# A change to a kernel

A Trainium2 kernel in raw Bass. Each change is traced through the code before it is run; then its result is given, and at the end why.

## The inputs

The reference program's inputs, by name, type and shape:

~~~text
L0_attn_x: float32 [8, 256, 128]
L0_attn_Wz: float32 [128, 128]
L0_attn_bz: float32 [128]
L0_attn_Wh: float32 [128, 128]
L0_attn_bh: float32 [128]
L0_ffn_Wqkv: float32 [6, 128, 3072]
L0_ffn_q_scale: float32 [6, 64]
L0_ffn_k_scale: float32 [6, 64]
L0_ffn_Wo: float32 [6, 1024, 128]
L0_ffn_ln_g: float32 [6, 128]
L0_ffn_ln_b: float32 [6, 128]
L0_ffn_W1: float32 [6, 128, 682]
L0_ffn_b1: float32 [6, 682]
L0_ffn_W2: float32 [6, 341, 128]
L0_ffn_b2: float32 [6, 128]
L1_attn_Wqa: float32 [128, 64]
L1_attn_Wqb: float32 [64, 128]
L1_attn_Wkva: float32 [128, 32]
L1_attn_Wkvb: float32 [32, 64]
L1_attn_Wout: float32 [128, 128]
L1_attn_bout: float32 [128]
L1_ffn_W1: float32 [8, 128, 512]
L1_ffn_b1: float32 [8, 512]
L1_ffn_W2: float32 [8, 512, 128]
L1_ffn_b2: float32 [8, 128]
L1_ffn_Wg: float32 [128, 8]
L1_ffn_bg: float32 [8]
~~~

## The kernel

This version passes the check below. Parts that the changes do not touch are left out, as marked.

~~~python
import math
from contextlib import ExitStack
import numpy as np
import concourse.bass as bass
from concourse import mybir
from concourse.bass import ds
F32 = mybir.dt.float32
BF16 = mybir.dt.bfloat16
I32 = mybir.dt.int32
U32 = mybir.dt.uint32
ALU = mybir.AluOpType
ACT = mybir.ActivationFunctionType
AX = mybir.AxisListType
P = 128
D = 128
NB, SEQ = 8, 256
# ... lines 17 to 34 left out
TILES = NB * NT
NSLOT = 2
ROWN = D + 4
REGION = TILES
NTL = NSLOT * TILES + NE - 1
PAD_TILES = NTL - NSLOT * TILES + 1
NROWS = (NE * REGION + PAD_TILES) * P
NBUF = 5
TG = 4
NGR = TILES // TG
GW = TG * P
# ... lines 46 to 56 left out
for _name, _n in (("later", P), ("ones", P), ("region", NE * NT), ("same", NE * NT), ("dest", NSLOT * TILES * 2),
                  ("tile", NTL), ("fill", TILES)):
# ... lines 59 to 61 left out
class Signal:
    def __init__(self, sem, per=1, credit=0):
        self.sem, self.per, self.credit = sem, per, credit
    def after(self, n, k=None):
        return (n + self.credit) * self.per + (self.per if k is None else k) if self.per > 1 else n + self.credit + 1
    def start(self, eng):
        if self.credit:
            eng.sem_inc(self.sem, self.credit * self.per)
# ... lines 70 to 76 left out
def mixed_kernel(nc, A, out):
    with ExitStack() as ctx:
        def sb(name, shape, dt=F32):
            return ctx.enter_context(nc.sbuf_tensor(name, shape, dt))
        def sig(name, per=1, credit=0):
            return Signal(ctx.enter_context(nc.semaphore(name)), per, credit)
# ... lines 83 to 168 left out
        wst, wmv = sb("wst", [P, TILES, 6]), sb("wmv", [P, TILES, 2])
        wve, wy = sb("wve", [P, TILES]), sb("wy", [P, TILES])
# ... lines 171 to 175 left out
        dix, dixf = sb("dix", [P, NT, 8], U32), sb("dixf", [P, NSLOT, NT])
# ... lines 177 to 180 left out
        acc = sb("acc", [P, NB * SEQ])
# ... lines 182 to 185 left out
        parts = late[:, 0:NSLOT * TILES * D].rearrange("p (m t d) -> p m t d", m=NSLOT, t=TILES)
# ... lines 187 to 195 left out
        oh = late[:, 32:64].rearrange("p (m t e) -> p m t e", m=NSLOT, t=NT)
        spot = late[:, 64:96].rearrange("p (m t e) -> p m t e", m=NSLOT, t=NT)
        dwx = late[:, 96:128].rearrange("p (m t e) -> p m t e", m=NSLOT, t=NT)
        member, run, cum, place = (late[:, 128 + 16 * k:144 + 16 * k] for k in range(4))
        member_run = late[:, 128:160]
        slot = late[:, 208:212].rearrange("p (m t) -> p m t", m=NSLOT)
        dpx = late[:, 212:216].rearrange("p (m t) -> p m t", m=NSLOT)
        slot_u = [late[:, o:o + 4].bitcast(U32) for o in (216, 220, 232)]
        count = late[:, 224:224 + NE]
        xg = [x[:, :, :, :].rearrange("p m h d -> p (m h d)")[:, 0:NSLOT * NT * ROWN].rearrange("p (m t c) -> p m t c", m=NSLOT, t=NT)
              for x in (t1, t2)] + [wo[:, :, :].rearrange("p c k -> p (c k)")[:, 0:NSLOT * NT * ROWN].rearrange("p (m t c) -> p m t c", m=NSLOT, t=NT)]
# ... lines 207 to 209 left out
        over = late[:, 256:256 + NE * TILES].rearrange("p (e k) -> p e k", e=NE)
        ntile = late[:, 384:384 + NE]
        tend = late[:, 392:392 + NE]
        past = late[:, 400:400 + NTL * NE].rearrange("p (i e) -> p i e", i=NTL)
        tex = late[:, 720:720 + NTL]
        tst = late[:, 760:760 + NTL]
        tex_i = late[:, 800:800 + NTL].bitcast(I32)
        trow_i = late[:, 840:840 + NTL].bitcast(I32)
        blank = cst("blank")
        rows = nc.dram_tensor("rows", (NROWS, ROWN), F32, kind="Internal").ap()
        halves = nc.dram_tensor("halves", (NSLOT * TILES * P + NTL * P, D), F32, kind="Internal").ap()
        xtok = acc[:, :].rearrange("p (t d) -> p t d", d=D)
        ld_const, ld_gru = sig("ld_const"), sig("ld_gru")
        ld_x = [sig(f"ld_x{g}") for g in range(NGR)]
        held = sig("held")
        ld_exp = sig("ld_exp")
        ld_tail, st_out = sig("ld_tail"), sig("st_out")
        cast_done = sig("cast_done")
        zeroed, zeroed_k = sig("zeroed"), sig("zeroed_k")
        x_turned = sig("x_turned")
        ln_in = sig("ln_in", credit=1)
        ln_t1 = sig("ln_t1", credit=1)
        ln_tok = sig("ln_tok", credit=1)
        ln_stats = sig("ln_stats", credit=1)
        ln_st, ln_mv, ln_ve, ln_rs = (sig(x, credit=1) for x in ("ln_st", "ln_mv", "ln_ve", "ln_rs"))
        exp_set = sig("exp_set")
        ln_ng = sig("ln_ng", per=2)
        ln_t2 = sig("ln_t2", credit=1)
        ln_out = sig("ln_out", credit=1)
        w_turn, w_keep, w_norm, w_back, w_out = (sig(x) for x in ("w_turn", "w_keep", "w_norm", "w_back", "w_out"))
        w_mv, w_rs = sig("w_mv", per=2), sig("w_rs", per=2)
        gru_b, gru_scan, gru_res = (sig(x) for x in ("gru_b", "gru_scan", "gru_res"))
        zh_done, z_sig = sig("zh_done", per=2), sig("z_sig", per=2)
        ld_rot = sig("ld_rot", per=16 * 6)
        ld_qkv = [sig(f"ld_qkv{h}", per=16) for h in range(2)]
        ld_wo = [sig(f"ld_wo{h}", per=16) for h in range(2)]
        ld_up, ld_down = sig("ld_up", per=16 * 7), sig("ld_down", per=16 * 3)
        tabs = sig("tabs", credit=1)
        xs_in, xs_part, ln_part = (sig(x) for x in ("xs_in", "xs_part", "ln_part"))
        q_mm, k_mm, v_mm = (sig(x, credit=4) for x in ("q_mm", "k_mm", "v_mm"))
        qt_mm, kt_mm, s_mm = (sig(x, credit=4) for x in ("qt_mm", "kt_mm", "s_mm"))
        pt_mm, o_mm, ot_mm = (sig(x, credit=4) for x in ("pt_mm", "o_mm", "ot_mm"))
        y_mm = sig("y_mm", credit=6)
        q_sq, k_sq, v_ev = (sig(x, credit=2) for x in ("q_sq", "k_sq", "v_ev"))
        qt_ev, kt_ev, p_exp, pt_ev, ot_ev = (sig(x, credit=4) for x in ("qt_ev", "kt_ev", "p_exp", "pt_ev", "ot_ev"))
        q_mul, k_mul = sig("q_mul", credit=2), sig("k_mul", credit=2)
        s_max, p_sum, p_inv, o_norm = (sig(x, credit=4) for x in ("s_max", "p_sum", "p_inv", "o_norm"))
        ss_red, nr = sig("ss_red", credit=4), sig("nr", per=NR_STEPS)
        u_res = sig("u_res", credit=2)
        s_set, s_seed = sig("s_set"), sig("s_seed")
        sq_half, q_add, k_add, q_norm, k_norm = (sig(x, credit=2) for x in ("sq_half", "q_add", "k_add", "q_norm", "k_norm"))
        v_dma = [sig(f"v_dma{j}", per=16 * (10 if j % NT == 0 else 8), credit=1) for j in range(UPB)]
        h_mm, f_mm = sig("h_mm", per=FC), sig("f_mm")
        g_act, h_mul = sig("g_act", per=FC), sig("h_mul", per=FC, credit=2)
        f_res = sig("f_res", credit=NB)
        add_u = sig("add_u")
        cswap = sig("cswap")
        lat_mm, lat_ev, c_pq, c_pk, c_pv = (sig(x, credit=2) for x in ("lat_mm", "lat_ev", "c_pq", "c_pk", "c_pv"))
        c_mq, c_mk, c_cq, c_ck, cv_ev, c_cv = (sig(x, credit=2) for x in ("c_mq", "c_mk", "c_cq", "c_ck", "cv_ev", "c_cv"))
        c_ckm = sig("c_ckm", per=2)
        c_s, c_max, c_exp, c_pt = (sig(x, credit=12) for x in ("c_s", "c_max", "c_exp", "c_pt"))
        c_pta, c_ptd = sig("c_pta", credit=6), sig("c_ptd", credit=6)
        c_vz, c_one = sig("c_vz"), sig("c_one")
        c_o = sig("c_o")
        c_nrm = sig("c_nrm", per=2, credit=2)
        c_y, c_res = sig("c_y"), sig("c_res", credit=3)
        LN_STEPS, ROW_SET, ROWS_END, DIFF, MEMBER, PLACE, GATE_STEPS = 3, 8, 11, 14, 18, 20, 20
        LAST = NB - 2
        def logit_step(g):
            return 1 if g < LAST else ROWS_END + 1
        def row_step(g, n):
            return n + 1 if g + 1 < LAST else n
        TABLE = 12
        W_BANK, B_BANK = (4, 5, 6, 6), (7, 4, 5, 0)
        ld_late = sig("ld_late")
        d_lmm, d_e, d_count = sig("d_lmm", credit=1), sig("d_e"), sig("d_count")
        d_ln, d_ch, d_tab = sig("d_ln", per=LN_STEPS), sig("d_ch", per=GATE_STEPS, credit=1), sig("d_tab")
        g_rs, g_back, g_out = sig("g_rs", per=2), sig("g_back"), sig("g_out")
        xg_set, xg_sent = sig("xg_set", per=2), sig("xg_sent", per=16 * NSLOT * NT)
        d_wT, d_wTev, d_b2 = (sig(x) for x in ("d_wT", "d_wTev", "d_b2"))
        e_row = [sig(f"e_row{k}") for k in range(NBUF)]
        e_sent = [sig(f"e_sent{k}") for k in range(NBUF)]
# ... lines 292 to 298 stand in the diff
                   lat_mm, c_pq, c_pk, c_pv, c_s, c_pt, d_lmm),
            "act": (ln_out, ln_tok, q_sq, k_sq, v_ev, qt_ev, kt_ev, p_exp, pt_ev, ot_ev,
                    cv_ev, lat_ev, c_exp, c_pta),
            "dve": (ln_in, ln_st, ln_mv, ln_stats, q_mul, k_mul, s_max, p_sum, p_inv, o_norm,
                    ss_red, u_res, h_mul, f_res,
                    c_mq, c_mk, c_max, c_ptd, c_nrm, c_res, d_ch),
            "pool": (tabs, ln_ve, ln_rs, sq_half, q_add, k_add, q_norm, k_norm, c_cq, c_ck, c_cv),
            "sp": tuple(v_dma),
        }
        LN_C = DEPTH * NB
        def ln_pair(m):
            return LN_C if isinstance(m, int) and m == LN_C - 1 else m
        def ln_seq(b):
            return LN_C + b if b else LN_C - 1
        def hold(eng):
            eng.sem_inc(held.sem, 1)
        def col(t, a):
            return t[:, a:a + 1]
        def ln_turn_in(pe, i, src, dst):
            pe.wait_ge(ln_tok.sem, ln_tok.after(i - 1))
            for t in range(NT):
                mm = pe.transpose(dst[:, t * P:(t + 1) * P], src[:, t * P:(t + 1) * P], ident)
            mm.then_inc(ln_t1.sem, 1)
        def ln_keep(act, i, src, dst):
            act.wait_ge(ln_t1.sem, ln_t1.after(i))
            act.wait_ge(ln_stats.sem, ln_stats.after(i - 1))
            act.activation(dst, src, ACT.Copy).then_inc(ln_tok.sem, 1)
        def ln_turn_out(pe, i, dst):
            pe.wait_ge(ln_stats.sem, ln_stats.after(i))
            pe.wait_ge(ln_out.sem, ln_out.after(i - 1))
            for t in range(NT):
                mm = pe.transpose(dst[:, t * P:(t + 1) * P], lnx[:, t, :], ident)
            mm.then_inc(ln_t2.sem, 1)
        def ln_moments(dve, i, src):
            dve.wait_ge(ln_tok.sem, ln_tok.after(i))
            for t in range(NT):
                ins = dve.bn_stats(lnst[:, t, :], src[:, t, :])
            ins.then_inc(ln_st.sem, 1)
            dve.wait_ge(ln_st.sem, ln_st.after(i))
            dve.wait_ge(ln_ve.sem, ln_ve.after(i - 1))
            hold(dve)
            for t in range(NT):
                ins = dve.bn_aggr(lnmv[:, t, :], lnst[:, t, :])
            ins.then_inc(ln_mv.sem, 1)
        def ln_rsqrt(pool, i):
            pool.wait_ge(ln_mv.sem, ln_mv.after(i))
            pool.wait_ge(ln_stats.sem, ln_stats.after(i - 1))
            hold(pool)
            pool.tensor_scalar(lnve[:, :], lnmv[:, :, 1], EPS, 1.0, ALU.add, ALU.mult).then_inc(ln_ve.sem, 1)
            pool.wait_ge(ln_ve.sem, ln_ve.after(i))
            pool.tensor_tensor(lny[:, :], lnve[:, :], mhalf[:, 0:NT], ALU.pow).then_inc(ln_rs.sem, 1)
        def ln_normalise(dve, i, src):
            dve.wait_ge(ln_rs.sem, ln_rs.after(i))
            dve.wait_ge(ln_t2.sem, ln_t2.after(i - 1))
            for t in range(NT):
                ins = dve.tensor_scalar(lnx[:, t, :], src[:, t, :], lnmv[:, t, 0:1], lny[:, t:t + 1],
                                        ALU.subtract, ALU.mult)
            ins.then_inc(ln_stats.sem, 1)
        def ln_negate(pool, i):
            pool.wait_ge(ln_rs.sem, ln_rs.after(ln_pair(i)))
            hold(pool)
            pool.tensor_scalar(lnve[:, :], lnmv[:, :, 0], -1.0, 0.0, ALU.mult, ALU.add).then_inc(ln_ng.sem, 1)
            pool.wait_ge(ln_ng.sem, ln_ng.after(i, 1))
            pool.tensor_tensor(lnnb[:, :], lnve[:, :], lny[:, :], ALU.mult).then_inc(ln_ng.sem, 1)
        def ln_scale(act, i):
            act.wait_ge(ln_ng.sem, ln_ng.after(i))
            if isinstance(i, int) and i == NI - 1:
                act.wait_ge(ln_t2.sem, ln_t2.after(ln_seq(0)))
            for t in range(NT):
                ins = act.activation(lnx[:, t, :], lnk[:, t, :], ACT.Identity, bias=lnnb[:, t:t + 1], scale=lny[:, t:t + 1])
            ins.then_inc(ln_stats.sem, 1)
        def seq_cols(b, n=SEQ, off=0):
            return ds(b * SEQ + off, n) if not isinstance(b, int) else slice(b * SEQ + off, b * SEQ + off + n)
        def shifted_copy(pool, dst, b, part, n):
            h = D // 2
            pool.tensor_copy(dst[:, 1:SEQ], uT[:, seq_cols(b, SEQ - 1)]).then_inc(part.sem, 1)
            pool.wait_ge(part.sem, part.after(n))
            hold(pool)
            return pool.tensor_copy(dst[0:h, :], uT[0:h, seq_cols(b)])
        def tokens(s):
            return acc[:, seq_cols(s)].rearrange("p (t d) -> p t d", t=NT)
# ... lines 380 to 461 left out
        def wide_turn(pe, g):
# ... lines 463 to 465 left out
            for t in range(TG):
                mm = pe.transpose(bank[6][:, t * P:(t + 1) * P], xcols(g * TG + t), ident)
            mm.then_inc(w_turn.sem, 1)
        def wide_back(pe, w, g):
            pe.wait_ge(w_norm.sem, w_norm.after(NGR * w + g))
            if w or g:
                pe.wait_ge(w_out.sem, w_out.after(NGR * w + g - 1))
            for t in range(TG):
                mm = pe.transpose(bank[7][:, t * P:(t + 1) * P], wnorm[:, g * TG + t, 0:D], ident)
            mm.then_inc(w_back.sem, 1)
        def wide_out(act, w, g):
            act.wait_ge(w_back.sem, w_back.after(NGR * w + g))
            act.activation(uT[:, g * GW:(g + 1) * GW] if w else xn1[g], bank[7][:, :], ACT.Copy).then_inc(w_out.sem, 1)
        def wide_moments(dve, w, g):
            if w:
                dve.wait_ge(w_keep.sem, w_keep.after(g))
            else:
                dve.wait_ge(ld_x[g].sem, 16 * (2 if g == 0 else 1))
            for t in range(g * TG, (g + 1) * TG):
                ins = dve.bn_stats(wst[:, t, :], xtok[:, t, :])
            ins.then_inc(w_mv.sem, 1)
            dve.wait_ge(w_mv.sem, w_mv.after(NGR * w + g, 1))
            for t in range(g * TG, (g + 1) * TG):
                ins = dve.bn_aggr(wmv[:, t, :], wst[:, t, :])
            ins.then_inc(w_mv.sem, 1)
        def wide_rsqrt(pool, w, g):
            c = slice(g * TG, (g + 1) * TG)
            pool.wait_ge(w_mv.sem, w_mv.after(NGR * w + g))
            pool.tensor_scalar(wve[:, c], wmv[:, c, 1], EPS, 1.0, ALU.add, ALU.mult).then_inc(w_rs.sem, 1)
            pool.wait_ge(w_rs.sem, w_rs.after(NGR * w + g, 1))
            pool.tensor_tensor(wy[:, c], wve[:, c], mhalf[:, 0:TG], ALU.pow).then_inc(w_rs.sem, 1)
        def wide_normalise(dve, w, g):
            dve.wait_ge(w_rs.sem, w_rs.after(NGR * w + g))
            for t in range(g * TG, (g + 1) * TG):
# ... lines 500 to 503 left out
        def source_pe(pe, g):
            if g:
                pe.wait_ge(ld_x[g].sem, 16)
            if g >= 2:
                pe.wait_ge(gru_res.sem, gru_res.after(g - 1))
            for t in range(TG):
                mm = pe.transpose(src_bank[g][:, t * P:(t + 1) * P], xtok[:, TG * g + t, :], ident)
# ... lines 511 to 524 left out
        def keep_act(act, g):
            act.wait_ge(w_turn.sem, w_turn.after(g))
            act.activation(xtok[:, g * TG:(g + 1) * TG, :].rearrange("p t d -> p (t d)"), bank[6][:, :],
                           ACT.Copy).then_inc(w_keep.sem, 1)
        def scan_dve(dve, g):
# ... lines 530 to 535 left out
            for q in range(GW // SEQ):
# ... lines 537 to 541 left out
            dve.tensor_tensor(xT[:, g * GW:(g + 1) * GW], src_bank[g][:, :], hs[g], ALU.add).then_inc(gru_res.sem, 1)
        def gru_pe(pe):
            pe.wait_ge(ld_x[0].sem, 32)
# ... lines 545 to 622 left out
        def gru_pool(pool):
            for g in range(NGR):
# ... lines 625 to 631 left out
            pool.wait_ge(w_out.sem, w_out.after(NGR))
# ... lines 633 to 661 left out
        def layers_pe(pe):
            for i, j, live, has, unit in units(pe):
                if isinstance(i, int) and (i, j) == (0, UPB):
                    pe.wait_ge(gru_res.sem, gru_res.after(NGR - 1))
                    pe.wait_ge(gru_b.sem, gru_b.after(NGR - 1))
                    pe.wait_ge(z_sig.sem, z_sig.after(NGR - 1))
# ... lines 668 to 671 left out
                if isinstance(i, int) and (i, j) == (1, 1):
                    pe.wait_ge(w_keep.sem, w_keep.after(NGR - 1))
                    pe.wait_ge(w_out.sem, w_out.after(2 * NGR - 1))
# ... lines 675 to 787 left out
        def layers_act(act):
# ... lines 789 to 791 left out
            for i, j, live, has, unit in units(act):
# ... lines 793 to 868 left out
                if isinstance(i, int) and (i, j) == (NI, UPB):
                    ln_keep(act, ln_seq(0), first[0], acc[:, 0:SEQ])
# ... lines 871 to 990 left out
        def layers_pool(pool):
            for i, j, live, has, unit in units(pool):
# ... lines 993 to 995 left out
                if isinstance(i, int) and (i, j) == (1, UPB):
                    pool.wait_ge(w_out.sem, w_out.after(2 * NGR - 1))
# ... lines 998 to 1083 left out
        def blank_rows(sp, part):
            n = NROWS // P // BLANKS
            dst = rows.rearrange("(r p) c -> p r c", p=P)[:, part * n:(part + 1) * n, :]
# ... lines 1087 to 1166 left out
        def twin_rows(pool, c, p, again):
            if again:
                pool.wait_ge(xg_sent.sem, xg_sent.after(c - 2))
            pool.tensor_copy(xg[p][:, :, :, D:D + 2],
                             cst("dest").rearrange("p (m t c) -> p m t c", m=NSLOT, t=TILES)[:, :, ds(c * NT, NT), :]).then_inc(xg_set.sem, 1)
# ... lines 1172 to 1196 left out
        def choose_member(dve, g):
# ... lines 1198 to 1204 left out
            link(dve, dve.tensor_copy(dixf[:, :, :].rearrange("p m t -> p t m"), dix[:, :, 0:NSLOT]), g, DIFF + 2)
            link(dve, dve.tensor_tensor(oh, cst("iota").unsqueeze(1).unsqueeze(1).broadcast_to([P, NSLOT, NT, NE]),
                                        dixf[:, :, :].unsqueeze(3).broadcast_to([P, NSLOT, NT, NE]), ALU.is_equal), g, DIFF + 3)
# ... lines 1208 to 1213 left out
        def choose_rows(dve, g, p):
            k = g + 1
            link(dve, dve.tensor_tensor(spot, oh, place.rearrange("p (e t) -> p t e", e=NE).unsqueeze(1).broadcast_to([P, NSLOT, NT, NE]),
# ... lines 1217 to 1223 left out
            link(dve, dve.tensor_tensor(dwx, oh, dpx.unsqueeze(3).broadcast_to([P, NSLOT, NT, NE]), ALU.mult), k, row_step(g, 7))
# ... lines 1225 to 1229 left out
        def send_rows(pool, g, p):
            pool.wait_ge(xg_set.sem, xg_set.after(g))
            pool.wait_ge(d_ch.sem, d_ch.after(g + 1, row_step(g, ROW_SET)))
            for m in range(NSLOT):
                for t in range(NT):
                    k = m * NT + t
                    pool.indirect_dma_start(rows[:, :], bass.IndirectOffsetOnAxis(ap=slot_u[p][:, k:k + 1], axis=0),
                                            xg[p][:, m, t, :], None).then_inc(xg_sent.sem, 16)
        def lat_pe(pe):
# ... lines 1239 to 1376 left out
            for g in range(NGR - 1):
# ... lines 1378 to 1388 left out
        def lat_act(act):
            act.preload_act_table(ACT.Exp)
            for s, par, live in pairs():
                a = s - 1
                for m in range(NQ):
# ... lines 1394 to 1403 left out
                    for r in range(KVH):
# ... lines 1405 to 1419 left out
                        if r == 0 and m == 0 and live(0):
                            ln_keep(act, LN_C + s, bank[0][:, 0:SEQ], acc[:, seq_cols(s)])
# ... lines 1422 to 1437 left out
        def lat_dve(dve):
# ... lines 1439 to 1455 left out
            for s, par, live in pairs():
                a, c = s - 1, s - 2
                for m in range(NQ):
# ... lines 1459 to 1482 left out
                    if m == 1 and live(2):
                        dve.wait_ge(c_y.sem, c_y.after(c))
                        dve.tensor_tensor(acc[:, seq_cols(c)], bank[0][:, 0:SEQ], acc[:, seq_cols(c)], ALU.add).then_inc(c_res.sem, 1)
# ... lines 1486 to 1513 left out
            x = acc[:, seq_cols(NB - 1)]
# ... lines 1515 to 1561 left out
            twin_rows(pool, NB - 1, 2, False)
            send_rows(pool, LAST, LAST % 2)
            send_rows(pool, NB - 1, 2)
        def choose_back(pe, g):
            k = g * TG // NT + TG // NT
            pe.wait_ge(d_ch.sem, d_ch.after(k, row_step(k - 1, ROWS_END)))
            if g == NGR - 1:
                pe.wait_ge(d_wTev.sem, d_wTev.after(g - 1))
            for t in range(TG):
                mm = pe.transpose(bank[W_BANK[g]][0:NE, t * P:(t + 1) * P], wA[:, g * TG + t, :], ident)
            mm.then_inc(d_wT.sem, 1)
        def choose_shift(pe, g):
            pe.wait_ge(d_wTev.sem, d_wTev.after(g))
            if g == NGR - 1:
                pe.wait_ge(c_res.sem, c_res.after(NB - 1))
            for t in range(TG):
                o = (g * TG + t) * P
                mm = pe.matmul(bank[B_BANK[g]][:, t * P:(t + 1) * P], dwT[:, o:o + P], b2e[:, :], start=True, stop=True)
            mm.then_inc(d_b2.sem, 1)
        def gate_pe(pe):
            pe.wait_ge(d_ch.sem, d_ch.after(NB, row_step(NB - 1, ROWS_END)))
            pe.matmul(bank[3][:, 0:NE * NT], cst("ones"), run, start=True, stop=True).then_inc(d_count.sem, 1)
            choose_back(pe, NGR - 1)
            for g in range(2, NGR):
                choose_shift(pe, g)
        def keep_back(act, g):
            act.wait_ge(d_wT.sem, d_wT.after(g))
            act.activation(dwT[:, g * GW:(g + 1) * GW], bank[W_BANK[g]][0:NE, :], ACT.Copy).then_inc(d_wTev.sem, 1)
        def keep_gate(act, g):
            act.wait_ge(g_back.sem, g_back.after(g))
            act.wait_ge(d_lmm.sem, d_lmm.after(g - 1))
            act.activation(xnG, bank[2][:, 0:SEQ], ACT.Copy).then_inc(g_out.sem, 1)
        def gate_exp(act, g):
            act.wait_ge(d_ch.sem, d_ch.after(g, DIFF))
            act.activation(dexp[:, :], ddiff[:, :], ACT.Exp).then_inc(d_e.sem, 1)
        def gate_act(act):
            keep_gate(act, LAST)
            for g in range(NGR - 1):
                keep_back(act, g)
            gate_exp(act, LAST)
            keep_gate(act, NB - 1)
            gate_exp(act, NB - 1)
            keep_back(act, NGR - 1)
        def gate_dve(dve):
            k = 0
            def step(ins):
                nonlocal k
                k += 1
                ins.then_inc(d_tab.sem, 1)
                dve.wait_ge(d_tab.sem, k)
            dve.wait_ge(d_count.sem, d_count.after(NB))
            step(dve.tensor_tensor(count, bank[3][:, 0:NE * NT].rearrange("p (e t) -> p e t", e=NE)[:, :, 0],
                                   cst("region").rearrange("p (e t) -> p e t", e=NE)[:, :, 0], ALU.subtract))
            step(dve.tensor_tensor(over, count.unsqueeze(2).broadcast_to([P, NE, TILES]),
                                   cst("fill").unsqueeze(1).broadcast_to([P, NE, TILES]), ALU.is_gt))
            step(dve.tensor_reduce(ntile, over, AX.X, ALU.add))
            step(dve.tensor_tensor_scan(tend, cst("ones")[:, 0:NE], ntile, 0.0, ALU.mult, ALU.add))
            tile = cst("tile").unsqueeze(2).broadcast_to([P, NTL, NE])
            step(dve.tensor_tensor(past, tile, tend.unsqueeze(1).broadcast_to([P, NTL, NE]), ALU.is_ge))
            step(dve.tensor_reduce(tex, past, AX.X, ALU.add))
            step(dve.tensor_tensor(past, past, ntile.unsqueeze(1).broadcast_to([P, NTL, NE]), ALU.mult))
            step(dve.tensor_reduce(tst, past, AX.X, ALU.add))
            step(dve.tensor_tensor(tst, cst("tile"), tst, ALU.subtract))
            step(dve.scalar_tensor_tensor(out=tst, in0=tex, scalar=float(REGION), in1=tst, op0=ALU.mult, op1=ALU.add))
            step(dve.tensor_scalar(trow_i, tst, float(P), None, ALU.mult))
            step(dve.tensor_scalar(tex_i, tex, float(NE - 1), None, ALU.min))
            for g in range(NGR):
                a = acc[:, g * GW:(g + 1) * GW]
                dve.wait_ge(d_b2.sem, d_b2.after(g))
                dve.tensor_tensor(a, a, bank[B_BANK[g]][:, :], ALU.add).then_inc(d_tab.sem, 1)
        def turns_of(k, i):
            return 16 * (i // NBUF + 1) if k is None else 16 * ((NTL - 1 - k) // NBUF + 1)
        def sorted_sp(sp):
            sp.wait_ge(d_tab.sem, TABLE)
            sp.wait_ge(xg_sent.sem, xg_sent.after(NB - 1))
            for i in range(NTL):
                row = sp.value_load(trow_i[0:1, i:i + 1], min_val=0, max_val=NROWS - P)
                if i >= NBUF:
                    sp.wait_ge(e_idx.sem, i - NBUF + 1)
                    sp.wait_ge(e_y.sem, i - NBUF + 1)
# ... lines 1642 to 1654 stand in the diff
            sp.wait_ge(st_out.sem, 16 * NGR)
        def sorted_pe(pe):
            pe.wait_ge(d_tab.sem, TABLE + NGR)
            for i in range(NTL + 2):
                if i < NTL:
                    pe.wait_ge(e_row[i % NBUF].sem, turns_of(None, i))
                    if i >= 2:
                        pe.wait_ge(e_xT.sem, i - 1)
                    pe.transpose(bank[i % 2][:, 0:P], rowbuf[i % NBUF][:, 0:D], ident).then_inc(e_turn.sem, 1)
                if 1 <= i <= NTL:
                    n = i - 1
                    pe.wait_ge(e_w.sem, 2 * n + 1)
                    pe.wait_ge(e_xT.sem, n + 1)
                    if n >= 2:
                        pe.wait_ge(e_gelu.sem, n - 1)
                    for c in range(EC):
                        mm = pe.matmul(bank[2 + n % 2][:, c * P:(c + 1) * P], wbuf[n % 3][:, c * P:(c + 1) * P], xTe[n % 2],
                                       start=True, stop=True)
                    mm.then_inc(e_up.sem, 1)
                if i >= 2:
                    n = i - 2
                    pe.wait_ge(e_gelu.sem, n + 1)
                    if n >= 2:
                        pe.wait_ge(e_y.sem, n - 1)
                    for c in range(EC):
                        mm = pe.matmul(bank[4 + n % 2][:, 0:P], hbuf[n % 2][:, c * P:(c + 1) * P],
                                       wbuf[n % 3][:, DFF + c * P:DFF + (c + 1) * P], start=(c == 0), stop=(c == EC - 1))
                    mm.then_inc(e_down.sem, 1)
        def sorted_act(act):
            act.preload_act_table(ACT.Gelu)
            for i in range(NTL + 1):
                if i < NTL:
                    act.wait_ge(e_up.sem, i + 1)
                    act.wait_ge(e_w.sem, 2 * i + 2)
                    if i >= 2:
                        act.wait_ge(e_down.sem, i - 1)
                    for c in range(EC):
                        ins = act.activation(hbuf[i % 2][:, c * P:(c + 1) * P], bank[2 + i % 2][:, c * P:(c + 1) * P], ACT.Gelu,
                                             bias=b1buf[i % 3][:, c:c + 1])
                    ins.then_inc(e_gelu.sem, 1)
                if i:
                    n = i - 1
                    act.wait_ge(e_down.sem, n + 1)
                    if n >= NBUF:
                        act.wait_ge(e_sent[n % NBUF].sem, turns_of(None, n - NBUF))
                    act.activation(ybuf[n % NBUF], bank[4 + n % 2][:, 0:P], ACT.Identity,
                                   scale=rowbuf[n % NBUF][:, D + 2:D + 3]).then_inc(e_y.sem, 1)
        def sorted_dve(dve):
            dve.wait_ge(ld_exp.sem, 16 * (NE + 1))
            for i in range(NTL):
                e = dve.value_load(tex_i[0:1, i:i + 1], min_val=0, max_val=NE - 1)
                if i >= 3:
                    dve.wait_ge(e_down.sem, i - 2)
                dve.tensor_copy(wbuf[i % 3], we[:, ds(e, 1), :, :].rearrange("p e m f -> p (e m f)")).then_inc(e_w.sem, 1)
                if i >= 3:
                    dve.wait_ge(e_gelu.sem, i - 2)
                dve.tensor_copy(b1buf[i % 3], b1e[:, ds(e, 1), :].rearrange("p e c -> p (e c)")).then_inc(e_w.sem, 1)
                dve.wait_ge(e_turn.sem, i + 1)
                if i >= 2:
                    dve.wait_ge(e_up.sem, i - 1)
                dve.tensor_copy(xTe[i % 2], bank[i % 2][:, 0:P]).then_inc(e_xT.sem, 1)
                dve.wait_ge(e_row[i % NBUF].sem, turns_of(None, i))
                if i >= NBUF:
                    dve.wait_ge(e_sent[i % NBUF].sem, turns_of(None, i - NBUF))
# ... lines 1719 to 1732 stand in the diff
                pool.wait_ge(e_idx.sem, i + 1)
                pool.indirect_dma_start(halves[:, :], bass.IndirectOffsetOnAxis(ap=yidx[:, i % NBUF:i % NBUF + 1], axis=0),
                                        ybuf[i % NBUF], None).then_inc(e_sent[i % NBUF].sem, 16)
        block = ctx.enter_context(nc.Block())
        @block.sync
        def _(sp):
            for x in credited["sp"]:
                x.start(sp)
            sp.dma_start(const[:, 0:P], A["const"][:, 0:P]).then_inc(ld_x[0].sem, 16)
            for g in range(NGR):
                sp.dma_start(xtok[:, g * TG:(g + 1) * TG, :],
                             A["L0_attn_x"].rearrange("b (t p) d -> p (b t) d", p=P)[:, g * TG:(g + 1) * TG, :]).then_inc(ld_x[g].sem, 16)
            for m, (w, b) in enumerate((("L0_attn_Wz", "L0_attn_bz"), ("L0_attn_Wh", "L0_attn_bh"))):
                sp.dma_start(wzh[:, m, :], A[w]).then_inc(ld_gru.sem, 16)
                sp.dma_start(bzh[:, m:m + 1], A[b].rearrange("(p o) -> p o", o=1), allow_slow_non_contiguous=True).then_inc(ld_gru.sem, 16)
            sp.dma_start(const[:, P:], A["const"][:, P:CONST_N]).then_inc(ld_const.sem, 16)
            load_rot(sp, 0)
            for h in range(2):
                load_qkv(sp, 0, h)
            tail_loads(sp)
            layers_sp(sp)
            sp.wait_ge(y_mm.sem, y_mm.after(DEPTH * NB * 2 - 1))
            sp.dma_start(late_const, A["const"][:, CONST_N:]).then_inc(ld_late.sem, 16)
            sp.dma_start(we[:, :, 0, :], A["L1_ffn_W1"].rearrange("e p f -> p e f")).then_inc(ld_exp.sem, 16)
            for e in range(NE):
                sp.dma_start(we[:, e, 1, :].rearrange("p (c d) -> p c d", c=EC),
                             A["L1_ffn_W2"][e].rearrange("(c p) d -> p c d", p=P)).then_inc(ld_exp.sem, 16)
            sorted_sp(sp)
        @block.gpsimd
        def _(pool):
            for x in credited["pool"]:
                x.start(pool)
            pool.memset(mhalf[:, :], -0.5).then_inc(exp_set.sem, 1)
            pool.memset(vBD[:, 0], 0.0).then_inc(zeroed.sem, 1)
            pool.wait_ge(exp_set.sem, 1)
            gru_pool(pool)
            layers_pool(pool)
            lat_pool(pool)
            sorted_pool(pool)
        @block.scalar
        def _(act):
            for x in credited["act"]:
                x.start(act)
            act.preload_act_table(ACT.Sigmoid)
            act.memzero(kBD[:, :, :, :, :]).then_inc(zeroed_k.sem, 1)
            gru_act(act)
            act.wait_ge(zeroed_k.sem, 2)
            layers_act(act)
            lat_act(act)
            gate_act(act)
            sorted_act(act)
        @block.vector
        def _(dve):
            for x in credited["dve"]:
                x.start(dve)
            dve.memset(lns[:, 0:1], 0.0)
            dve.memset(magic[:, :], MAGIC)
            dve.memset(xs[:, 0:1], 0.0).then_inc(zeroed_k.sem, 1)
            gru_dve(dve)
            layers_dve(dve)
            lat_dve(dve)
            gate_dve(dve)
            sorted_dve(dve)
        @block.tensor
        def _(pe):
            for x in credited["pe"]:
                x.start(pe)
            gru_pe(pe)
            pe.wait_ge(ld_const.sem, 16)
            pe.wait_ge(zeroed_k.sem, 2)
            layers_pe(pe)
            lat_pe(pe)
            gate_pe(pe)
            sorted_pe(pe)
def constants():
    c = np.zeros((P, CONST_N + LATE_N), np.float32)
    def put(name, v):
        a, b = CONST_COLS[name]
        c[:v.shape[0], a:b] = v.reshape(v.shape[0], b - a)
    f32 = np.float32
    put("ident", np.eye(P, dtype=f32))
    half = np.arange(0, DH, 2, dtype=f32)
    inv_freq = (f32(1.0) / f32(10000.0) ** (half / f32(DH))).astype(f32)
    tok = np.arange(SEQ, dtype=f32)
    freqs = (tok[:, None] * inv_freq[None, :]).astype(np.float64)
    base = ((half + f32(0.4 * DH)) / f32(1.4 * DH)).astype(np.float64)
    power = ((tok - SEQ // 2) / f32(WIN // 2)).astype(np.float64)
    scale = base[None, :] ** power[:, None]
    cos, sin = np.cos(freqs), np.sin(freqs)
    rot = np.zeros((SEQ, 4, DH))
    for m, s in ((0, QK_SCALE * scale), (2, 1.0 / scale)):
        rot[:, m] = np.concatenate([cos * s, cos * s], -1)
        rot[:, m + 1] = np.concatenate([-sin * s, sin * s], -1)
    put("rot", rot.reshape(NT, P, 4, DH).transpose(1, 0, 2, 3).astype(f32))
    inv8 = (f32(1.0) / f32(10000.0) ** (np.arange(0, QD, 2, dtype=f32) / f32(QD))).astype(f32)
    ang = (tok[:, None] * inv8[None, :]).astype(np.float64)
    pair = (np.arange(P) % QD) // 2
    sign = np.where(np.arange(P) % 2 == 0, -1.0, 1.0)[:, None]
    put("rope", np.concatenate([np.cos(ang)[:, pair].T, np.sin(ang)[:, pair].T * sign], 1).astype(f32))
    rows = np.arange(P)
    put("rowmask", (rows[:, None] % (GRP * QD) // QD == np.arange(GRP)[None, :]).astype(f32))
    put("iota", np.tile(np.arange(NE, dtype=f32), (P, 1)))
    i, j = np.arange(WIN)[:, None], np.arange(2 * WIN)[None, :]
    band = np.where((i <= j) & (j <= i + WIN), 0.0, NEG)
    edge = np.where(j < WIN, NEG, 0.0) + 0.0 * i
    both = np.stack([np.concatenate([band + edge] + [band] * (NWT - 1), 0), np.tile(band, (NWT, 1))], 1)
    put("band", both.astype(f32))
    tri = np.where(rows[None, :] <= rows[:, None], 0.0, NEG)
    empty = np.zeros((P, ROWN), f32)
    empty[:, D] = NSLOT * TILES * P + rows
    empty[:, D + 1] = P
    put("blank", empty)
    put("later", np.where(rows[:, None] >= rows[None, :], -1.0, 0.0).astype(f32))
    put("ones", np.ones((P, P), f32))
# ... lines 1847 to 1853 stand in the diff
    put("causal", np.stack([np.tile(tri, (1, 4)), np.tile(np.concatenate([0.0 * tri, tri], 1), (1, 2))], 1).astype(f32))
    return c
_INS = ['L0_attn_x', 'L0_attn_Wz', 'L0_attn_bz', 'L0_attn_Wh', 'L0_attn_bh', 'L0_ffn_Wqkv', 'L0_ffn_q_scale',
        'L0_ffn_k_scale', 'L0_ffn_Wo', 'L0_ffn_ln_g', 'L0_ffn_ln_b', 'L0_ffn_W1', 'L0_ffn_b1', 'L0_ffn_W2', 'L0_ffn_b2',
        'L1_attn_Wqa', 'L1_attn_Wqb', 'L1_attn_Wkva', 'L1_attn_Wkvb', 'L1_attn_Wout', 'L1_attn_bout', 'L1_ffn_W1',
        'L1_ffn_b1', 'L1_ffn_W2', 'L1_ffn_b2', 'L1_ffn_Wg', 'L1_ffn_bg']
def kernel(**inputs):
    import concourse.bacc as _bacc
    from concourse.bass_utils import run_bass_kernel_spmd as _run
    nc = _bacc.Bacc("TRN2", target_bir_lowering=False, num_devices=1)
    arrays = {name: np.ascontiguousarray(inputs[name]) for name in _INS}
    arrays["const"] = constants()
    A = {}
    for name, a in arrays.items():
        A[name] = nc.dram_tensor(f"in_{name}_dram", a.shape, mybir.dt.from_np(a.dtype), kind="ExternalInput").ap()
    out = nc.dram_tensor("out_0_dram", (NB, SEQ, D), F32, kind="ExternalOutput").ap()
    mixed_kernel(nc, A, out)
    r = _run(nc, [{f"in_{name}_dram": a for name, a in arrays.items()}], core_ids=[0])
    return r.results[0]["out_0_dram"]
~~~

## The check

Each version is built for the chip and then run in the instruction-level simulator with its race detector on. The run must end, and the outputs must be finite and agree with the reference within bounds. A version can fail by a data race, a semaphore race, a deadlock, NaN or inf, wrong values, a read of memory that it has not written, or a refusal by the build. The simulator fills memory that was never written with NaN and refuses most reads of bytes that still belong to an earlier tile. The race detector takes semaphore waits and drains, with what follows from them, as order. Queue order serves between TensorE's matmuls and transposes, except in the row-tile case below; on another engine it does not order a compute instruction's write after an earlier compute instruction's read, whatever the distance. It also counts as data races, when nothing orders them, two engines on one PSUM bank and 32-partition quadrant, reads included; two matmuls from different row tiles of one tiling mode into one bank and quadrant; and two Pool instructions in which different Q7 cores both read or both write the same 16 partitions, the cores being counted from each operand's start partition. A wait on an engine's compute instruction covers its earlier compute instructions. Most reads of SBUF or PSUM bytes last written under another tensor's name are refused, padding included.

## Change 1, to the kernel above

~~~diff
--- before.py
+++ after.py
@@ -292,7 +292,7 @@
         e_turn, e_xT, e_w, e_up, e_gelu, e_down, e_y, e_idx = (
             sig(x) for x in ("e_turn", "e_xT", "e_w", "e_up", "e_gelu", "e_down", "e_y", "e_idx"))
         f_part = [sig(f"f_part{g}") for g in range(NGR)]
-        f_acc = sig("f_acc", per=NSLOT)
+        f_acc = sig("f_acc")
         TAIL_LOADS = 10
         credited = {
             "pe": (ln_t1, ln_t2, q_mm, k_mm, v_mm, qt_mm, kt_mm, s_mm, pt_mm, o_mm, ot_mm, y_mm,
@@ -1642,13 +1642,12 @@
                 sp.dma_start(rowbuf[i % NBUF], rows[ds(row, P), :]).then_inc(e_row[i % NBUF].sem, 16)
             for k in range(NBUF):
                 sp.wait_ge(e_sent[k].sem, turns_of(k, 0))
+            for m in range(NSLOT):
+                slab = halves[m * TILES * P:(m + 1) * TILES * P, :].rearrange("(p t) d -> p t d", t=TILES)
+                for g in range(NGR):
+                    sp.dma_start(parts[:, m, g * TG:(g + 1) * TG, :], slab[:, g * TG:(g + 1) * TG, :]).then_inc(f_part[g].sem, 16)
             for g in range(NGR):
-                for m in range(NSLOT):
-                    o = (m * TILES + g * TG) * P
-                    sp.dma_start(parts[:, m, g * TG:(g + 1) * TG, :],
-                                 halves[o:o + GW, :].rearrange("(t p) d -> p t d", p=P)).then_inc(f_part[g].sem, 16)
-            for g in range(NGR):
-                sp.wait_ge(f_acc.sem, f_acc.after(g))
+                sp.wait_ge(f_acc.sem, NGR + g + 1)
                 b = g * GW // SEQ
                 sp.dma_start(out[b:b + GW // SEQ].rearrange("b (t p) d -> p (b t) d", p=P),
                              xtok[:, g * TG:(g + 1) * TG, :]).then_inc(st_out.sem, 16)
@@ -1719,14 +1718,14 @@
                 r = rowbuf[i % NBUF]
                 dve.scalar_tensor_tensor(out=yidx[:, i % NBUF:i % NBUF + 1], in0=r[:, D + 1:D + 2], scalar=float(i),
                                          in1=r[:, D:D + 1], op0=ALU.mult, op1=ALU.add).then_inc(e_idx.sem, 1)
-            for g in range(NGR):
-                dve.wait_ge(f_part[g].sem, 32)
-                a = acc[:, g * GW:(g + 1) * GW]
-                for m in range(NSLOT):
+            for m in range(NSLOT):
+                if m:
+                    dve.wait_ge(f_acc.sem, NGR)
+                for g in range(NGR):
+                    dve.wait_ge(f_part[g].sem, 16 * (m + 1))
+                    a = acc[:, g * GW:(g + 1) * GW]
                     dve.tensor_tensor(a, a, parts[:, m, g * TG:(g + 1) * TG, :].rearrange("p t d -> p (t d)"),
                                       ALU.add).then_inc(f_acc.sem, 1)
-                    if m == 0:
-                        dve.wait_ge(f_acc.sem, f_acc.after(g, 1))
         def sorted_pool(pool):
             for i in range(NTL):
                 pool.wait_ge(e_y.sem, i + 1)
@@ -1847,7 +1846,7 @@
     put("region", np.tile(np.repeat(np.arange(NE, dtype=f32) * (REGION * P), NT), (P, 1)))
     put("same", np.tile((np.arange(NT) > 0).astype(f32), (P, NE)))
     dest = np.zeros((P, NSLOT, TILES, 2), f32)
-    dest[..., 0] = (np.arange(NSLOT)[:, None] * TILES + np.arange(TILES)[None, :]) * P + rows[:, None, None]
+    dest[..., 0] = (np.arange(NSLOT)[:, None] * P + rows[:, None, None]) * TILES + np.arange(TILES)[None, :]
     put("dest", dest)
     put("tile", np.tile(np.arange(NTL, dtype=f32), (P, 1)))
     put("fill", np.tile(np.arange(TILES, dtype=f32) * P, (P, 1)))
~~~

### Trace

1. Hunks in the diff's order.
- `f_acc` changes from `per=NSLOT` to the default `per=1`.
- In `sorted_sp` the loads into `parts` change from g outer, m inner to m outer, g inner. The source becomes a slab of `halves` viewed `(p t) d`, and the output wait becomes `NGR + g + 1`.
- In `sorted_dve` the loops are swapped. The `f_part[g]` wait is `16 * (m + 1)` where it was 32, and one `f_acc` wait at `NGR` stands before m=1.
- In `constants`, `dest[..., 0]` gets a new row formula.
- Touched: `halves`, `parts` (a view of `late`), `acc`, `f_part`, `f_acc`, `st_out`, `dest`.

2. Sizes. SEQ is 256 and P is 128, so NT = 2 fits `xtok` and `acc`. TILES = 8·2 = 16, TG = 4, NGR = 4, GW = 512, NSLOT = 2. The slab for m=0 is rows 0..2047 and for m=1 rows 2048..4095. Both lie inside `NSLOT * TILES * P + NTL * P`.

3. Does the new row formula match the new read? `(np.arange(NSLOT)[:, None] * P + rows[:, None, None]) * TILES + np.arange(TILES)[None, :]` broadcasts (2,1) with (128,1,1) to (128,2,1). After the multiply and the add it is (128,2,16), the shape of `dest[..., 0]`. The value is m·2048 + p·16 + t.
- First: m=0, p=0, t=0 gives 0.
- Middle: m=1, p=5, t=3 gives 2048+80+3 = 2131.
- Last: m=1, p=127, t=15 gives 2048+2032+15 = 4095.
The slab read takes partition p and tile t from row m·2048 + p·16 + t, since `"(p t) d -> p t d"` has t=16. The two agree for each sample.

4. Do twins still pick the right entries? `twin_rows` copies `[:, :, ds(c * NT, NT), :]`, so token tile c·2+t carries t index c·2+t, and `xtok` uses the same tile index. Column D+1 of `dest` stays 0, so `yidx` = 0·i + row. The values are at most 4095, exact in fp32. Blank rows hold 4096 + row with P in column D+1, so they land from 4096 upward and miss the slabs. The mapping stays one to one over 0..4095, so each half is written exactly once.

5. Load shapes. The destination `parts[:, m, g * TG:(g + 1) * TG, :]` is [128, 4, 128]; the source `slab[:, g * TG:(g + 1) * TG, :]` is [128, 4, 128] with a 16·128 row pitch. The SBUF partition is dim 0 on the destination. Each partition takes one contiguous run of 512 fp32. The DRAM step from one contiguous run to the next is free here. Nothing illegal shows here.

6. Do the loads still follow the scatter? `for k in range(NBUF): sp.wait_ge(e_sent[k].sem, turns_of(k, 0))` stays before both nests. For each k it awaits the last turn of buffer k, so `halves` is complete and the older contents of `late` meet the same order as before. The reordering puts no load ahead of those waits.

7. `f_acc` by hand. DVE m=0 makes four adds for g=0..3, taking `f_acc` to 1, 2, 3, 4. Then `dve.wait_ge(f_acc.sem, NGR)` waits for 4, which covers all four adds. For m=1 the add on group g takes it to 5+g. SP waits `NGR + g + 1` = 5, 6, 7, 8. Only DVE increments, one instruction after another, so value 5+g means the m=1 add of group g is done. The read-modify-write of `a` in m=1 is ordered behind m=0 by the wait at 4. Groups use disjoint columns of `acc`. The old `f_acc.after(g, 1)` wait inside the loop is gone, and the wait at 4 does its job. No deadlock: SP issues all eight loads before it waits on `f_acc`, and DVE needs only those loads.

8. `f_part` by hand. SP issues, with no wait between them: (m0,g0), (m0,g1), (m0,g2), (m0,g3), (m1,g0), (m1,g1), (m1,g2), (m1,g3). Each ends in `.then_inc(f_part[g].sem, 16)`. So `f_part[0]` is incremented by the first and by the fifth load. DVE at m=0, g=0 executes `dve.wait_ge(f_part[g].sem, 16 * (m + 1))`, that is 16. Which increments can meet it?
- Load (m0,g0) alone gives 16.
- Load (m1,g0) alone also gives 16, as would a mixture of engine completions from the two.
Does anything hold (m1,g0) back until (m0,g0) has landed or until DVE passed the wait? Between them SP has only three other `dma_start` lines; the first following SP wait is `f_acc` at 5, after all the loads are issued. Being on one issuing queue is not an order: the Trainium skill's page "DMA: Bandwidth & Descriptors" says two DMAs in flight that share one semaphore can satisfy an intermediate threshold before the earlier one has fully landed, since each of up to 16 SDMA engines posts its own +1. The three loads between are distance, not order.

9. Is the old code free of this? It waited `dve.wait_ge(f_part[g].sem, 32)`, the full total of both loads, and only one combination of increments makes 32. The new m=1 wait of 32 is sound the same way. The new m=0 wait of 16 is not, for each of g=0..3. Step 8 therefore stands as an intermediate wait on a semaphore with two unordered producers.

10. What would follow on data? If (m1,g0) met the wait, the add at m=0 would read `parts[:, 0, 0:4, :]` while (m0,g0) is still writing. That is also an unordered access to SBUF, but it depends on the ambiguous wait; the ambiguity itself is the primary defect. In a simulator that completes the loads in issue order the values would come out right, so wrong values are not the first thing expected.

11. Remaining place: the output stores. SP waits 5+g, then stores `xtok` group g, and later `st_out` is awaited at 16·4 = 64, the full total. `f_acc` has no other use in the printed lines, and `per` dropping to 1 affects no printed `after` call. Closed.

12. Weighing. The layout change of `dest` and slab is consistent, the accumulation order is carried by `f_acc`, and bounds hold. The fault is the wait at 16 on `f_part[g]`, to which two unordered loads both add 16. It is present on every schedule as an ambiguity, whereas the read of a half-loaded `parts` is only possible. The forecast is a refusal by the race detector for a semaphore race at the m=0 wait; a data race report on `parts` is the next likeliest form.

Verdict before the run: it fails with a semaphore race (chance of passing: 8 in 100).

### Result

The version failed with a semaphore race.

~~~text
SemaphoreRace: DVE (I-7548) waits for semaphore $251 f_part0 >= 16, which can be met by SP (I-1478) (incremented it to 16) and also by SP (I-1482) (incremented it to 32): on hardware the wait may pass after either.
~~~

## Trying a fix

Step 8 found this: `f_part0 >= 16` is DVE's wait for m=0, g=0; the SP instructions reaching 16 and 32 are loads (m0,g0) and (m1,g0). All four groups share the slip. The two slabs need separate semaphores, each awaited only at its full total.

~~~diff
--- before.py
+++ after.py
@@ -1646,5 +1646,5 @@
                 slab = halves[m * TILES * P:(m + 1) * TILES * P, :].rearrange("(p t) d -> p t d", t=TILES)
                 for g in range(NGR):
-                    sp.dma_start(parts[:, m, g * TG:(g + 1) * TG, :], slab[:, g * TG:(g + 1) * TG, :]).then_inc(f_part[g].sem, 16)
+                    sp.dma_start(parts[:, m, g * TG:(g + 1) * TG, :], slab[:, g * TG:(g + 1) * TG, :]).then_inc(f_part[2 * m + g // 2].sem, 16)
             for g in range(NGR):
                 sp.wait_ge(f_acc.sem, NGR + g + 1)
@@ -1723,5 +1723,5 @@
                     dve.wait_ge(f_acc.sem, NGR)
                 for g in range(NGR):
-                    dve.wait_ge(f_part[g].sem, 16 * (m + 1))
+                    dve.wait_ge(f_part[2 * m + g // 2].sem, 32)
                     a = acc[:, g * GW:(g + 1) * GW]
                     dve.tensor_tensor(a, a, parts[:, m, g * TG:(g + 1) * TG, :].rearrange("p t d -> p (t d)"),
~~~

Index `2 * m + g // 2` gives 0, 0, 1, 1 for m=0 and 2, 2, 3, 3 for m=1. Each semaphore receives exactly two loads, so 32 requires both and no later load adds to it. No semaphore is allocated, which matters with `f_part0` already at $251 of 256. All loads still precede the SP waits on `f_acc`, so no deadlock arises. The remaining risk is a second fault in the new row layout, which the trace found consistent. Chance of passing: 93 in 100.

The patched version passed the check.

The pass confirms that the race on `f_part[g]` is gone and that no second fault stood behind it in the simulator; the patched version was not run on a chip. The patch cures the fault: each of the four semaphores now takes two loads of one slab and is awaited only at 32. It gives up a separate wait per group, since the add for g=0 now also waits for the load of g=1, and g=2 for g=3. The m=0 adds still need no m=1 load.

## Why change 1 failed

The rule is in the message: two increments with no order between them must not both be able to meet one wait. Before the change both loads of a group shared the semaphore too, but the wait at 32, the full total, protected them. A chip would be exposed as well: by the DMA page the later load's engine completions can fill the count, so the first add could read stale bytes of `parts`.

The trace in hindsight. The forecast was right. Step 8 decided it, by setting the wait at 16 against two loads of 16 each and finding no SP wait before `f_acc` at 5. Step 10's early read of `parts` has the same root; its remark that values would come out right in the simulator was not tested by a run. The pass of the patched version, which keeps them, agrees with steps 3, 4 and 7 on the row mapping and the `f_acc` counts of 4 and 5 to 8, in the simulator only.

To carry over. When a wait for the total of two DMAs on one semaphore is split into waits for each, check that the first threshold cannot be reached by the later DMA while both are in flight; give each wait a semaphore that only the loads it needs increment, and wait for their full total, or keep the shared semaphore and order the later DMA after that wait or after the full increment of the earlier DMA.
